# A change to a kernel

A Trainium2 kernel in raw Bass. Each change is traced through the code before it is run; then its result is given, and at the end why.

## The inputs

From the reference program:

~~~python
kernel_name = 'mk_metaformer_d1_conv_nchw1024_r4_c70659'
~~~

The reference program's inputs, by name, type and shape:

~~~text
x: float32 [8, 256, 32, 32]
L0_conv_in_proj_w: float32 [768, 256]
L0_conv_in_proj_b: float32 [768]
L0_conv_dw_w: float32 [256, 1, 3]
L0_conv_dw_b: float32 [256]
L0_conv_dbc_w: float32 [34, 256]
L0_conv_dbc_b: float32 [34]
L0_conv_A_log: float32 [2, 8]
L0_conv_Dparam: float32 [2]
L0_conv_mobius: float32 [2, 4]
L0_conv_out_proj_w: float32 [256, 256]
L0_conv_out_proj_b: float32 [256]
L0_ffn_gate_w: float32 [256, 8]
L0_ffn_gate_b: float32 [8]
L0_ffn_expert_w: float32 [8, 256, 256]
L0_ffn_expert_b: float32 [8, 256]
~~~

## The kernel

This version passes the check below. Parts that the changes do not touch are left out, as marked.

~~~python
from contextlib import ExitStack
import concourse.bass as bass
from concourse import mybir
F32 = mybir.dt.float32
F32R = mybir.dt.float32r
I32 = mybir.dt.int32
U32 = mybir.dt.uint32
ALU = mybir.AluOpType
ACT = mybir.ActivationFunctionType
AX = mybir.AxisListType
P = 128
SUB = 64
BIG = 1e30
GATE_MIN = 0.1
class Signal:
    def __init__(self, sem, per, start):
        self.sem, self.per, self.start = sem, per, start
    def at(self, unit, k):
        return unit * self.per + k + self.start
class Steps:
    def __init__(self, engine, counts, unit):
        self.engine, self.counts, self.unit, self.k = engine, counts, unit, 0
    def did(self, instruction):
        instruction.then_inc(self.counts.sem, 1)
        self.k += 1
    def settle(self):
        self.engine.wait_ge(self.counts.sem, self.counts.at(self.unit, self.k))
    def end(self):
        assert self.k == self.counts.per, (self.k, self.counts.per)
def metaformer(nc, x, in_w, in_b, dw_w, dw_b, dbc_w, dbc_b, a_log, d_par, mobius, out_w, out_b,
               gate_w, gate_b, exp_w, exp_b, out):
    NB, C, H, W = x.shape
    N = H * W
    HEADS, S = a_log.shape
    E = gate_w.shape[1]
    KC = C // P
    NT = N // P
    MI = in_w.shape[0] // P
    GB = 4
    NG = NB // GB
    ST = HEADS * GB
    R = 1 + 2 * S
    RW = P + R
    HALF = N // 2
    TPH = HALF // P
# ... lines 46 to 48 left out
    rows_d = nc.dram_tensor("rows_scratch", (NG * NT, ST, P, RW), F32).ap()
    y_d = nc.dram_tensor("y_scratch", (NG * NT, ST, P, P), F32).ap()
    rg_d = nc.dram_tensor("res_gate_scratch", (NB, P, 2 * KC * N), F32).ap()
    bc_d = nc.dram_tensor("bc_scratch", (2, S * ST, 6, P + SUB), F32).ap()
    with ExitStack() as ctx:
        def sb(name, shape, dt=F32):
            return ctx.enter_context(nc.sbuf_tensor(name, shape, dt))
        def sem(name):
            return ctx.enter_context(nc.semaphore(name))
        counted = []
        SMALL = 8
        def signal(name, per, start=1):
            counted.append(Signal(sem(name), per, start))
            return counted[-1]
# ... lines 63 to 66 left out
        wgate = [sb(f"wgate{v}", [P, KC, E], F32R) for v in "hl"]
# ... lines 68 to 76 left out
        gateb = sb("gateb", [P, E])
        expb = sb("expb", [E, C])
# ... lines 79 to 81 left out
        ident = sb("ident", [P, P])
# ... lines 83 to 85 left out
        before = sb("before", [P, P])
# ... lines 87 to 130 left out
        soft = [sb(f"soft{i}", [P, 3, TPH, E]) for i in range(2)]
        softs = sb("softs", [P, 3, TPH])
        wt = sb("wt", [E, HALF])
        bank = [ctx.enter_context(nc.psum_tensor(f"bank{i}", [P, 512], F32)) for i in range(8)]
        win_raw = xin[:, :, :].rearrange("p k n -> p (k n)")[:, 0:MI * C].rearrange("p (m c) -> p m c", c=C)
        wout_raw = xin[:, :, :].rearrange("p k n -> p (k n)")[:, MI * C:(MI + KC) * C].rearrange("p (m c) -> p m c", c=C)
        wexp_raw = ee[:, :, :].rearrange("p s n -> p (s n)").rearrange("p (j c) -> p j c", c=C)
# ... lines 138 to 143 left out
        ttm = [v.rearrange("p (t c) -> p t c", c=C)
               for v in (xf[:, 0, :], ysb[0][:, :, :].rearrange("p s n -> p (s n)"))]
        xn3 = xf[:, 1, :].rearrange("p (t c) -> p t c", c=C)
        zh, zl = (v[:, :, 0:HALF] for v in (xh, xl))
        rlf = rl[:, :, :].rearrange("p q n -> p (q n)")
        x3h, x3l = ((v[:, :, HALF:2 * HALF],
                     rlf[:, i * KC * HALF:(i + 1) * KC * HALF].rearrange("p (k n) -> p k n", k=KC))
                    for i, v in enumerate((xh, xl)))
        osb = stage[:, :, :].rearrange("p t c -> p (t c)")[:, 0:KC * HALF].rearrange("p (k n) -> p k n", k=KC)
# ... lines 153 to 211 left out
        gathered = [signal(f"gathered{i}", 16 * HEADS * TPH, start=16) for i in range(2)]
        idx3_ready = signal("idx3_ready", 1)
        idx3_step = signal("idx3_step", 3)
        t3_full = [signal(f"t3_full{i}", 3) for i in range(2)]
        t3_free = [signal(f"t3_free{i}", 2) for i in range(2)]
        m3_full = [signal(f"m3_full{i}", 3) for i in range(2)]
        m3_free = [signal(f"m3_free{i}", 3) for i in range(2)]
        r3_full = [signal(f"r3_full{i}", E // 2 + (i < KC)) for i in range(TPH)]
        r3_free = [signal(f"r3_free{i}", E // 2 + (i < KC)) for i in range(TPH)]
        y_gated = signal("y_gated", KC)
        z_ready = signal("z_ready", KC)
        zh_ready = signal("zh_ready", KC)
        zl_ready = signal("zl_ready", KC)
# ... lines 225 to 230 left out
        soft_exp = signal("soft_exp", 1)
        w3_ready = signal("w3_ready", 1)
        out_stored = signal("out_stored", 16)
        dve3 = signal("dve3", 2 * TPH + 1 + 8)
        dve3_ffn = signal("dve3_ffn", TPH * (E // 2))
        block = ctx.enter_context(nc.Block())
        CHUNKS = NG * NT
        A_BANK, B_BANK, SY_BANK = 4, 5, 6
        def bc(ap, axis, n):
            shape = list(ap.shape)
            shape.insert(axis, n)
            return ap.unsqueeze(axis).broadcast_to(shape)
        def part_waits(engine):
            engine.sem_inc(parted, 1)
        def split3(hi_lo_w, hi_lo_x):
            return ((hi_lo_w[0], hi_lo_x[0]), (hi_lo_w[0], hi_lo_x[1]), (hi_lo_w[1], hi_lo_x[0]))
        @block.sync
        def _(sync):
            sync.dma_start(win_raw, in_w.rearrange("(m p) c -> p m c", p=P)).then_inc(win_in, 16)
            sync.dma_start(wout_raw, out_w.rearrange("(m p) c -> p m c", p=P)).then_inc(win_in, 16)
            sync.dma_start(dbcraw[:, :], dbc_w).then_inc(win_in, 16)
            for dst, src in (
                (mob[:, :, :].rearrange("p h q -> p (h q)"), mobius.rearrange("h q -> (h q)").partition_broadcast(P)),
                (inb[:, :], in_b.rearrange("(m p) -> p m", p=P)),
                (dww[:, :, :], dw_w.rearrange("(k p) o t -> p k (o t)", p=P)),
                (dwb[:, :], dw_b.rearrange("(k p) -> p k", p=P)),
                (dbcb[:, :, :].rearrange("p h r -> p (h r)"), dbc_b.partition_broadcast(P)),
                (acol[:, :, :].rearrange("p h s -> p (h s)"), a_log.rearrange("h s -> (h s)").partition_broadcast(P)),
                (gateraw[:, :, :], gate_w.rearrange("(k p) e -> p k e", p=P)),
                (expb[:, :], exp_b),
            ):
                sync.dma_start(dst, src).then_inc(small_in, 16)
            sync.dma_start(wexp_raw, exp_w.rearrange("e (k p) d -> p (e k) d", p=P)).then_inc(wexp_in, 16)
            sync.wait_ge(weights_t, 6)
            with sync.Fori(0, NB) as b:
                sync.wait_ge(tb_full[1].sem, tb_full[1].at(b, 0))
                sync.dma_start(xin[:, :, :], x_v[b]).then_inc(xin_ready.sem, 16)
                sync.wait_ge(gate_ready.sem, gate_ready.at(b, 1))
                sync.dma_start(rg_d[b], rg[:, :, :].rearrange("p k n -> p (k n)")).then_inc(rg_stored.sem, 16)
            sync.wait_ge(scattered.sem, scattered.at(NB, 0))
            with sync.Fori(0, CHUNKS // 2) as u:
                for par in range(2):
                    q = 2 * u + par
                    sync.wait_ge(sy_free[1].sem, sy_free[1].at(q, 0))
                    sync.dma_start(xr[par][:, :, :], rows_d[q].rearrange("s r c -> r s c")).then_inc(
                        xr_ready[par].sem, 16)
                    sync.wait_ge(a_free.sem, a_free.at(q, 2))
                    sync.dma_start(bc_d[par], r6[:, :, :].bitcast(F32)).then_inc(bc_stored.sem, 16)
                    sync.wait_ge(bc_stored.sem, bc_stored.at(q, 16))
                    part_waits(sync)
                    sync.wait_ge(b_full.sem, b_full.at(q, 0))
                    for g in range(4):
                        sync.dma_start(rl[32 * g:32 * g + 6, :, :].bitcast(F32),
                                       bc_d[par, 16 * g:16 * g + 16].rearrange("q r c -> r q c")).then_inc(
                            rl_ready.sem, 16)
                    sync.wait_ge(sy_free[0].sem, sy_free[0].at(q, 2))
                    sync.wait_ge(sy_free[1].sem, sy_free[1].at(q, 2))
                    sync.dma_start(y_d[q].rearrange("s r c -> r s c"), ysb[par][:, :, :]).then_inc(
                        y_stored[par].sem, 16)
            sync.wait_ge(rg_stored.sem, rg_stored.at(NB, 0))
            sync.dma_start(rg[:, :, :].rearrange("p k n -> p (k n)"), rg_d[0]).then_inc(rg3_ready.sem, 16)
            sync.dma_start(xin[:, :, :], x_v[0]).then_inc(x3_ready.sem, 16)
            def batch3(b, ahead):
                if ahead:
                    sync.wait_ge(z_ready.sem, z_ready.at(2 * b + 2, 0))
                    sync.dma_start(rg[:, :, :].rearrange("p k n -> p (k n)"), rg_d[b + 1]).then_inc(
                        rg3_ready.sem, 16)
                    sync.wait_ge(t_ready.sem, t_ready.at(2 * b + 2, 0))
                    sync.dma_start(xin[:, :, :], x_v[b + 1]).then_inc(x3_ready.sem, 16)
                for hf in range(2):
                    for k in range(KC):
                        sync.wait_ge(r3_free[k].sem, r3_free[k].at(2 * b + hf, E // 2 + 1))
                    sync.dma_start(out_v[b, :, :, hf * HALF:(hf + 1) * HALF], osb).then_inc(out_stored.sem, 16)
            with sync.Fori(0, NB - 1) as b:
                batch3(b, True)
            batch3(NB - 1, False)
            sync.wait_ge(out_stored.sem, out_stored.at(2 * NB, 0))
        @block.gpsimd
        def _(pool):
            pool.dma_start(outb[:, :], out_b.rearrange("(k p) -> p k", p=P)).then_inc(scattered.sem, 16)
            pool.dma_start(gateb[:, :], gate_b.partition_broadcast(P)).then_inc(gathered[0].sem, 16)
            pool.dma_start(dpar[:, :], d_par.partition_broadcast(P)).then_inc(gathered[1].sem, 16)
            pool.memset(ident[:, :], 0.0).then_inc(pool_setup, 1)
            for m in (cumu, cuml, before):
                pool.memset(m[:, :], 1.0).then_inc(pool_setup, 1)
# ... lines 316 to 378 left out
            def gather(b, hf):
                pool.wait_ge(idx3_ready.sem, idx3_ready.at(b, 1))
                part_waits(pool)
                for t in range(hf * TPH, (hf + 1) * TPH):
                    for h in range(HEADS):
                        pool.indirect_dma_start(
                            out=xtm[:, t, h * P:(h + 1) * P], out_offset=None,
                            in_=y_d.rearrange("q s r c -> (q s r) c"),
                            in_offset=bass.IndirectOffsetOnAxis(ap=idxu[:, h, t:t + 1], axis=0)).then_inc(
                            gathered[hf].sem, 16)
            def front3(b, hf, ahead):
                v = 2 * b + hf
                cols = slice(hf * HALF, (hf + 1) * HALF)
                for k in range(KC):
                    pool.wait_ge(y_gated.sem, y_gated.at(v, k + 1))
                    pool.tensor_tensor(z[:, k, :], z[:, k, :], rg[:, k, cols], ALU.add).then_inc(z_ready.sem, 1)
                for k in range(KC):
                    pool.wait_ge(zh_ready.sem, zh_ready.at(v, k + 1))
                    pool.tensor_tensor(zl[:, k, :], z[:, k, :], zh[:, k, :].bitcast(F32),
                                       ALU.subtract).then_inc(zl_ready.sem, 1)
                if ahead:
                    gather(b + 1, hf)
            gather(0, 0)
# ... lines 402 to 410 left out
        def _(act):
# ... lines 412 to 416 left out
            act.wait_ge(wexp_in, 16)
            act.activation(wexp[0][:, :, :], wexp_raw, ACT.Copy).then_inc(act_setup, 1)
            act.wait_ge(det_ready, 1)
            act.activation(cx[:, 11, :, 0], cx[:, 10, :, 0], ACT.Sqrt).then_inc(act_setup, 1)
            act.wait_ge(pads_done, 2)
            with act.Fori(0, NB) as b:
                for f in range(4):
                    act.wait_ge(tb_full[f % 2].sem, tb_full[f % 2].at(b, f // 2 + 1))
                    act.activation(xtm[:, 2 * f:2 * f + 2, :].rearrange("p t c -> p (t c)"), bank[f % 2][:, :],
                                   ACT.Copy).then_inc(tb_free[f % 2].sem, 1)
                act.wait_ge(stats_done.sem, stats_done.at(b, 1))
                act.activation(std[:, :], mv[:, :, 1], ACT.Sqrt).then_inc(std_done.sem, 1)
# ... lines 429 to 455 left out
            with act.Fori(0, CHUNKS) as q:
# ... lines 457 to 462 left out
                for i in range(2):
# ... lines 464 to 466 left out
                    act.activation(r6[:, 3 * i:3 * i + 3:2, P:P + SUB],
                                   bc(bank[A_BANK][0:S * ST, P + o:P + o + SUB], 1, 2),
                                   ACT.Copy).then_inc(rows_hi.sem, 1)
                act.wait_ge(args_ready.sem, args_ready.at(q, 1))
                act.activation(args[:, :, :], args[:, :, :], ACT.Exp).then_inc(exp_args.sem, 1)
# ... lines 472 to 474 left out
                act.activation(cwt[:, :], bank[A_BANK][:, 0:P], ACT.Copy)
                act.activation(dec[:, :], bank[A_BANK][:, P:P + 1], ACT.Copy).then_inc(a_free.sem, 1)
                act.wait_ge(dist_ready.sem, dist_ready.at(q, 1))
                act.wait_ge(k_ready.sem, k_ready.at(q, 0))
# ... lines 479 to 484 left out
            def front3(v, par):
                for k in range(KC):
                    act.wait_ge(z_ready.sem, z_ready.at(v, k + 1))
                    act.activation(zh[:, k, :], z[:, k, :], ACT.Copy).then_inc(zh_ready.sem, 1)
                for m in range(KC):
                    act.wait_ge(m3_full[m].sem, m3_full[m].at(v, 1))
                    act.activation(tcm[:, m, :], bank[2 + m][:, :], ACT.Silu,
                                   bias=outb[:, m:m + 1]).then_inc(m3_free[m].sem, 1)
                for f in range(2):
                    act.wait_ge(t3_full[f].sem, t3_full[f].at(v, 2))
                    act.activation(ttm[par][:, 2 * f:2 * f + 2, :].rearrange("p t c -> p (t c)"), bank[f][:, :],
                                   ACT.Copy).then_inc(t3_free[f].sem, 1)
                act.wait_ge(stats3.sem, stats3.at(v, 1))
                act.activation(std[:, 0:TPH], mv[:, 0:TPH, 1], ACT.Sqrt).then_inc(std3.sem, 1)
                for k in range(KC):
                    act.wait_ge(t3_full[k].sem, t3_full[k].at(v, 3))
                    act.activation(x3h[par][:, k, :], bank[k][:, :], ACT.Copy).then_inc(x3h_ready.sem, 1)
                act.wait_ge(soft_in.sem, soft_in.at(v, 1))
                act.activation(soft[par][:, 1], soft[par][:, 0], ACT.Exp).then_inc(soft_exp.sem, 1)
            def step3(v, par, ahead):
                act.wait_ge(m3_full[1].sem, m3_full[1].at(v, 2))
                act.activation(wt[:, :], bank[3][0:E, :], ACT.Copy).then_inc(m3_free[1].sem, 1)
                if ahead:
                    front3(v + 1, 1 - par)
                act.wait_ge(out_stored.sem, out_stored.at(v, 0))
                for k in range(KC):
                    act.wait_ge(r3_full[k].sem, r3_full[k].at(v, E // 2 + 1))
                    act.activation(osb[:, k, :], bank[4 + k][:, :], ACT.Copy).then_inc(r3_free[k].sem, 1)
            front3(0, 0)
            with act.Fori(0, NB - 1) as b:
                step3(2 * b, 0, True)
# ... lines 516 to 519 left out
        def _(pe):
# ... lines 521 to 640 left out
            def transpose_tiles(dst, src):
                for i in range(TPH):
                    last = pe.transpose(dst[:, i * P:(i + 1) * P], src(i), ident[:, :])
                return last
            def y_by_channels(b, hf):
                pe.wait_ge(gathered[hf].sem, gathered[hf].at(b + 1, 0))
                for k in range(KC):
                    pe.wait_ge(t3_free[k].sem, t3_free[k].at(2 * b + hf, 0))
                    transpose_tiles(bank[k], lambda i: xtm[:, TPH * hf + i, k * P:(k + 1) * P]).then_inc(
                        t3_full[k].sem, 1)
            def out_proj(v):
                pe.wait_ge(zl_ready.sem, zl_ready.at(v, KC))
                for m in range(KC):
                    pe.wait_ge(m3_free[m].sem, m3_free[m].at(v, 0))
                    for n, (w, x_) in enumerate(split3(wout, (zh, zl))):
                        for k in range(KC):
                            last = pe.matmul(bank[2 + m][:, :], w[:, k, m * P:(m + 1) * P], x_[:, k, :],
                                             start=(n + k == 0), stop=(n + k == 3))
                    last.then_inc(m3_full[m].sem, 1)
            def t_by_tokens(v):
                pe.wait_ge(t_ready.sem, t_ready.at(v, KC))
                for f in range(2):
                    pe.wait_ge(y_gated.sem, y_gated.at(v, f + 1))
                    for i in range(2):
                        t = 2 * f + i
                        for k in range(KC):
                            last = pe.transpose(bank[f][:, (KC * i + k) * P:(KC * i + k + 1) * P],
                                                tcm[:, k, t * P:(t + 1) * P], ident[:, :])
                    last.then_inc(t3_full[f].sem, 1)
            def normalised_by_channels(v):
                pe.wait_ge(xn3_ready.sem, xn3_ready.at(v, TPH))
                for k in range(KC):
                    pe.wait_ge(t3_free[k].sem, t3_free[k].at(v, 1))
                    transpose_tiles(bank[k], lambda i: xn3[:, i, k * P:(k + 1) * P]).then_inc(t3_full[k].sem, 1)
            def logits(v, par):
                for k in range(KC):
                    pe.wait_ge(t3_free[k].sem, t3_free[k].at(v, 2))
                pe.wait_ge(m3_free[0].sem, m3_free[0].at(v, 1))
                for i in range(TPH):
                    for n, (w, x_) in enumerate(split3(wgate, (x3h[par], x3l[par]))):
                        for k in range(KC):
                            last = pe.matmul(bank[2][:, i * E:(i + 1) * E], x_[:, k, i * P:(i + 1) * P],
                                             w[:, k, :], start=(n + k == 0), stop=(n + k == 3))
                last.then_inc(m3_full[0].sem, 1)
            def weights_by_experts(v, par):
                pe.wait_ge(w3_ready.sem, w3_ready.at(v, 1))
                pe.wait_ge(m3_free[1].sem, m3_free[1].at(v, 1))
                transpose_tiles(bank[3][0:E, :], lambda i: soft[par][:, 2, i, :]).then_inc(m3_full[1].sem, 1)
            def weighted_biases(v):
                pe.wait_ge(m3_free[0].sem, m3_free[0].at(v, 2))
                pe.wait_ge(m3_free[1].sem, m3_free[1].at(v, 2))
                for f in range(2):
                    for i in range(2):
                        t = 2 * f + i
                        last = pe.matmul(bank[2 + f][:, i * C:(i + 1) * C], wt[:, t * P:(t + 1) * P], expb[:, :],
                                         start=True, stop=True)
                    last.then_inc(m3_full[f].sem, 1)
            def experts(v, par, lo, hi):
                for n8 in range(lo, hi):
                    ep, i = divmod(n8, TPH)
                    pe.wait_ge(r3_free[i].sem, r3_free[i].at(v, ep))
                    for n, (w, x_) in enumerate(split3(wexp, (x3h[par], x3l[par]))):
                        for k in range(KC):
                            last = pe.matmul(bank[4 + i][:, :], x_[:, k, i * P:(i + 1) * P],
                                             w[:, 2 * ep * KC + k:2 * ep * KC + k + KC + 1:KC, :],
                                             start=(n + k == 0), stop=(n + k == 3))
                    last.then_inc(r3_full[i].sem, 1)
            def result_by_channels(v, par):
                for k in range(KC):
                    for i in range(TPH):
                        pe.wait_ge(r3_free[i].sem, r3_free[i].at(v, E // 2))
                    transpose_tiles(bank[4 + k], lambda i: ttm[par][:, i, k * P:(k + 1) * P]).then_inc(
                        r3_full[k].sem, 1)
            def step3(b, hf, ahead):
                v, par = 2 * b + hf, hf
                nb, nhf = (b, 1) if hf == 0 else (b + 1, 0)
                if ahead:
                    y_by_channels(nb, nhf)
                experts(v, par, 0, 1)
                weights_by_experts(v, par)
                experts(v, par, 1, 3)
                weighted_biases(v)
                experts(v, par, 3, 4)
                if ahead:
                    out_proj(v + 1)
                experts(v, par, 4, 7)
                if ahead:
                    t_by_tokens(v + 1)
                experts(v, par, 7, 11)
                if ahead:
                    normalised_by_channels(v + 1)
                experts(v, par, 11, 13)
                if ahead:
                    logits(v + 1, 1 - par)
                experts(v, par, 13, 16)
                result_by_channels(v, par)
            y_by_channels(0, 0)
            out_proj(0)
            t_by_tokens(0)
            normalised_by_channels(0)
            logits(0, 0)
            with pe.Fori(0, NB - 1) as b:
                step3(b, 0, True)
                step3(b, 1, True)
            step3(NB - 1, 0, True)
            step3(NB - 1, 1, False)
        @block.vector
        def _(dve):
            own = Steps(dve, dve_setup, 0)
            def tt(out, a, b, op):
                own.did(dve.tensor_tensor(out, a, b, op))
                own.settle()
            def ts(out, a, s1, s2, op0, op1=ALU.bypass):
                own.did(dve.tensor_scalar(out, a, s1, s2, op0, op1))
                own.settle()
# ... lines 756 to 808 left out
            def coef(i):
                return bc(mob[:, :, i], 2, NT)
# ... lines 811 to 1015 left out
            def next_rows(b):
                dve.wait_ge(idx3_ready.sem, idx3_ready.at(b, 1))
                dve.tensor_scalar(batch_no[:, :], batch_no[:, :], 1.0, None, ALU.add).then_inc(idx3_step.sem, 1)
                dve.wait_ge(idx3_step.sem, idx3_step.at(b, 1))
                dve.tensor_scalar(jump[:, :], batch_no[:, :], float(GB), float(NT * ST * P - GB * P), ALU.is_equal,
                                  ALU.mult).then_inc(idx3_step.sem, 1)
                dve.wait_ge(idx3_step.sem, idx3_step.at(b, 2))
                dve.tensor_scalar(idxf[:, :, :], idxf[:, :, :], jump[:, :], float(P), ALU.add, ALU.add).then_inc(
                    idx3_step.sem, 1)
                dve.wait_ge(idx3_step.sem, idx3_step.at(b, 3))
                for hf in range(2):
                    dve.wait_ge(gathered[hf].sem, gathered[hf].at(b + 1, 0))
                dve.tensor_copy(idxu[:, :, :], idxf[:, :, :]).then_inc(idx3_ready.sem, 1)
            def gate_y(b, hf):
                v = 2 * b + hf
                dve.wait_ge(rg3_ready.sem, rg3_ready.at(b, 16))
                dve.wait_ge(zl_ready.sem, zl_ready.at(v, 0))
                for k in range(KC):
                    dve.wait_ge(t3_full[k].sem, t3_full[k].at(v, 1))
                    dve.tensor_tensor(z[:, k, :], bank[k][:, :], rg[:, KC + k, hf * HALF:(hf + 1) * HALF],
                                      ALU.mult).then_inc(y_gated.sem, 1)
            def residual(b, hf):
                v = 2 * b + hf
                dve.wait_ge(x3_ready.sem, x3_ready.at(b, 16))
                for k in range(KC):
                    dve.wait_ge(m3_free[k].sem, m3_free[k].at(v, 1))
                    dve.tensor_tensor(tcm[:, k, :], tcm[:, k, :], xin[:, k, hf * HALF:(hf + 1) * HALF],
                                      ALU.add).then_inc(t_ready.sem, 1)
            def normalise(own, v, par):
                for i in range(TPH):
                    dve.wait_ge(t3_free[i // 2].sem, t3_free[i // 2].at(v, 1))
                    own.did(dve.bn_stats(bst[:, i, :], ttm[par][:, i, :]))
                own.settle()
                part_waits(dve)
                for i in range(TPH):
                    own.did(dve.bn_aggr(mv[:, i, :], bst[:, i, :]))
                own.settle()
                dve.tensor_scalar(mv[:, 0:TPH, 1], mv[:, 0:TPH, 1], eps_t, None, ALU.add).then_inc(stats3.sem, 1)
                dve.wait_ge(std3.sem, std3.at(v, 1))
                own.did(dve.reciprocal(rstd[:, 0:TPH], std[:, 0:TPH]))
                own.settle()
                for i in range(TPH):
                    dve.tensor_scalar(xn3[:, i, :], ttm[par][:, i, :], mv[:, i, 0:1], rstd[:, i:i + 1],
                                      ALU.subtract, ALU.mult).then_inc(xn3_ready.sem, 1)
            def low_part(v, par):
                for k in range(KC):
                    dve.wait_ge(x3h_ready.sem, x3h_ready.at(v, k + 1))
                    dve.tensor_tensor(x3l[par][:, k, :], bank[k][:, :], x3h[par][:, k, :].bitcast(F32),
                                      ALU.subtract).then_inc(t3_free[k].sem, 1)
            def softmax_in(own, v, par):
                sf = soft[par]
                dve.wait_ge(m3_full[0].sem, m3_full[0].at(v, 2))
                dve.tensor_tensor(sf[:, 0], bank[2][:, 0:TPH * E].rearrange("p (t e) -> p t e", e=E),
                                  bc(gateb[:, :], 1, TPH), ALU.add).then_inc(m3_free[0].sem, 1)
                dve.wait_ge(m3_free[0].sem, m3_free[0].at(v, 2))
                own.did(dve.tensor_reduce(softs[:, 0, :], sf[:, 0], AX.X, ALU.max))
                own.settle()
                dve.tensor_tensor(sf[:, 0], sf[:, 0], bc(softs[:, 0, :], 2, E), ALU.subtract).then_inc(
                    soft_in.sem, 1)
            def softmax_out(own, v, par):
                sf = soft[par]
                dve.wait_ge(soft_exp.sem, soft_exp.at(v, 1))
                own.did(dve.tensor_reduce(softs[:, 0, :], sf[:, 1], AX.X, ALU.add))
                own.settle()
                own.did(dve.reciprocal(softs[:, 1, :], softs[:, 0, :]))
                own.settle()
                own.did(dve.tensor_tensor(sf[:, 1], sf[:, 1], bc(softs[:, 1, :], 2, E), ALU.mult))
                own.settle()
                own.did(dve.scalar_tensor_tensor(sf[:, 1], sf[:, 1], GATE_MIN, sf[:, 1], ALU.is_ge, ALU.mult))
                own.settle()
                own.did(dve.tensor_reduce(softs[:, 0, :], sf[:, 1], AX.X, ALU.add))
                own.settle()
                own.did(dve.scalar_tensor_tensor(softs[:, 0, :], softs[:, 0, :], 0.0, softs[:, 0, :],
                                                 ALU.is_equal, ALU.add))
                own.settle()
                own.did(dve.reciprocal(softs[:, 1, :], softs[:, 0, :]))
                own.settle()
                dve.tensor_tensor(sf[:, 2], sf[:, 1], bc(softs[:, 1, :], 2, E), ALU.mult).then_inc(w3_ready.sem, 1)
            def add_biases(v, par):
                for i in range(TPH):
                    dve.wait_ge(r3_free[i].sem, r3_free[i].at(v, 1))
                for f in range(2):
                    tiles = ttm[par][:, 2 * f:2 * f + 2, :].rearrange("p t c -> p (t c)")
                    dve.wait_ge(m3_full[f].sem, m3_full[f].at(v, 3))
                    dve.tensor_tensor(tiles, tiles, bank[2 + f][:, :], ALU.add).then_inc(m3_free[f].sem, 1)
            def add_experts(v, par, pair):
                units = [divmod(n8, TPH) for n8 in (2 * pair, 2 * pair + 1)]
                for ep, i in units:
                    dve.wait_ge(r3_full[i].sem, r3_full[i].at(v, ep + 1))
                    if ep:
                        dve.wait_ge(r3_free[i].sem, r3_free[i].at(v, ep))
                    if ep == 1 and i % 2 == 0:
                        dve.wait_ge(m3_free[i // 2].sem, m3_free[i // 2].at(v, 3))
                    dve.scalar_tensor_tensor(ttm[par][:, i, :], bank[4 + i][:, 0:C],
                                             soft[par][:, 2, i, 2 * ep:2 * ep + 1], ttm[par][:, i, :],
                                             ALU.mult, ALU.add).then_inc(dve3_ffn.sem, 1)
                for n, (ep, i) in enumerate(units):
                    dve.wait_ge(dve3_ffn.sem, dve3_ffn.at(v, 2 * pair + n + 1))
                    dve.scalar_tensor_tensor(ttm[par][:, i, :], bank[4 + i][:, C:2 * C],
                                             soft[par][:, 2, i, 2 * ep + 1:2 * ep + 2], ttm[par][:, i, :],
                                             ALU.mult, ALU.add).then_inc(r3_free[i].sem, 1)
            def step3(b, hf, ahead, rows_ahead):
                v, par = 2 * b + hf, hf
                nb, nhf = (b, 1) if hf == 0 else (b + 1, 0)
                own = Steps(dve, dve3, v + 1)
                dve.wait_ge(w3_ready.sem, w3_ready.at(v, 1))
                add_experts(v, par, 0)
                if ahead:
                    gate_y(nb, nhf)
                add_experts(v, par, 1)
                add_biases(v, par)
                if rows_ahead:
                    next_rows(nb)
                add_experts(v, par, 2)
                if ahead:
                    residual(nb, nhf)
                add_experts(v, par, 3)
                if ahead:
                    normalise(own, v + 1, 1 - par)
                add_experts(v, par, 4)
                add_experts(v, par, 5)
                if ahead:
                    low_part(v + 1, 1 - par)
                add_experts(v, par, 6)
                if ahead:
                    softmax_in(own, v + 1, 1 - par)
                add_experts(v, par, 7)
                if ahead:
                    softmax_out(own, v + 1, 1 - par)
                    own.end()
            own = Steps(dve, dve3, 0)
            gate_y(0, 0)
            next_rows(0)
            residual(0, 0)
            normalise(own, 0, 0)
            low_part(0, 0)
            softmax_in(own, 0, 0)
            softmax_out(own, 0, 0)
            own.end()
            with dve.Fori(0, NB - 1) as b:
                step3(b, 0, True, False)
# ... lines 1157 to 1159 left out
_INS = ['x', 'L0_conv_in_proj_w', 'L0_conv_in_proj_b', 'L0_conv_dw_w', 'L0_conv_dw_b', 'L0_conv_dbc_w',
        'L0_conv_dbc_b', 'L0_conv_A_log', 'L0_conv_Dparam', 'L0_conv_mobius', 'L0_conv_out_proj_w',
        'L0_conv_out_proj_b', 'L0_ffn_gate_w', 'L0_ffn_gate_b', 'L0_ffn_expert_w', 'L0_ffn_expert_b']
def kernel(**inputs):
# ... lines 1164 to 1169 left out
    for name in _INS:
        a = _np.ascontiguousarray(inputs[name])
        arrays[f"in_{name}"] = a
        args.append(nc.dram_tensor(f"in_{name}", a.shape, _mybir.dt.from_np(a.dtype), kind="ExternalInput").ap())
    out = nc.dram_tensor("out_0", inputs["x"].shape, _mybir.dt.float32, kind="ExternalOutput").ap()
# ... lines 1175 to 1178 left out
~~~

## The check

Each version is built for the chip and then run in the instruction-level simulator with its race detector on. The run must end, and the outputs must be finite and agree with the reference within bounds. A version can fail by a data race, a semaphore race, a deadlock, NaN or inf, wrong values, a read of memory that it has not written, or a refusal by the build. The simulator fills memory that was never written with NaN and refuses most reads of bytes that still belong to an earlier tile. The race detector takes semaphore waits and drains, with what follows from them, as order. Queue order serves between TensorE's matmuls and transposes, except in the row-tile case below; on another engine it does not order a compute instruction's write after an earlier compute instruction's read, whatever the distance. It also counts as data races, when nothing orders them, two engines on one PSUM bank and 32-partition quadrant, reads included; two matmuls from different row tiles of one tiling mode into one bank and quadrant; and two Pool instructions in which different Q7 cores both read or both write the same 16 partitions, the cores being counted from each operand's start partition. A wait on an engine's compute instruction covers its earlier compute instructions. Most reads of SBUF or PSUM bytes last written under another tensor's name are refused, padding included.

## Change 1, to the kernel above

~~~diff
--- before.py
+++ after.py
@@ -131,6 +131,7 @@
         soft = [sb(f"soft{i}", [P, 3, TPH, E]) for i in range(2)]
         softs = sb("softs", [P, 3, TPH])
         wt = sb("wt", [E, HALF])
+        lgt = sb("lgt", [E, HALF])
         bank = [ctx.enter_context(nc.psum_tensor(f"bank{i}", [P, 512], F32)) for i in range(8)]
         win_raw = xin[:, :, :].rearrange("p k n -> p (k n)")[:, 0:MI * C].rearrange("p (m c) -> p m c", c=C)
         wout_raw = xin[:, :, :].rearrange("p k n -> p (k n)")[:, MI * C:(MI + KC) * C].rearrange("p (m c) -> p m c", c=C)
@@ -212,12 +213,21 @@
         gathered = [signal(f"gathered{i}", 16 * HEADS * TPH, start=16) for i in range(2)]
         idx3_ready = signal("idx3_ready", 1)
         idx3_step = signal("idx3_step", 3)
-        t3_full = [signal(f"t3_full{i}", 3) for i in range(2)]
-        t3_free = [signal(f"t3_free{i}", 2) for i in range(2)]
-        m3_full = [signal(f"m3_full{i}", 3) for i in range(2)]
-        m3_free = [signal(f"m3_free{i}", 3) for i in range(2)]
-        r3_full = [signal(f"r3_full{i}", E // 2 + (i < KC)) for i in range(TPH)]
-        r3_free = [signal(f"r3_free{i}", E // 2 + (i < KC)) for i in range(TPH)]
+        res_full = [signal(f"res_full{i}", 1) for i in range(2)]
+        res_free = [signal(f"res_free{i}", 1) for i in range(2)]
+        y_full = [signal(f"y_full{i}", 1) for i in range(2)]
+        wt_full = signal("wt_full", 1)
+        wt_ready = signal("wt_ready", 1)
+        bias_full = [signal(f"bias_full{i}", 1) for i in range(2)]
+        bias_added = [signal(f"bias_added{i}", 1) for i in range(2)]
+        t_full = [signal(f"t_full{i}", 1) for i in range(2)]
+        t_copied = [signal(f"t_copied{i}", 1) for i in range(2)]
+        xn_full = [signal(f"xn_full{i}", 1) for i in range(2)]
+        x3l_ready = [signal(f"x3l_ready{i}", 1) for i in range(2)]
+        m3_full = [signal(f"m3_full{i}", 2) for i in range(2)]
+        m3_free = [signal(f"m3_free{i}", 2) for i in range(2)]
+        r3_full = [signal(f"r3_full{i}", E // 2) for i in range(TPH)]
+        r3_free = [signal(f"r3_free{i}", E // 2) for i in range(TPH)]
         y_gated = signal("y_gated", KC)
         z_ready = signal("z_ready", KC)
         zh_ready = signal("zh_ready", KC)
@@ -231,7 +241,8 @@
         soft_exp = signal("soft_exp", 1)
         w3_ready = signal("w3_ready", 1)
         out_stored = signal("out_stored", 16)
-        dve3 = signal("dve3", 2 * TPH + 1 + 8)
+        dve3_soft = signal("dve3_soft", 7)
+        dve3 = signal("dve3", 2 * TPH + 2)
         dve3_ffn = signal("dve3_ffn", TPH * (E // 2))
         block = ctx.enter_context(nc.Block())
         CHUNKS = NG * NT
@@ -299,7 +310,7 @@
                     sync.dma_start(xin[:, :, :], x_v[b + 1]).then_inc(x3_ready.sem, 16)
                 for hf in range(2):
                     for k in range(KC):
-                        sync.wait_ge(r3_free[k].sem, r3_free[k].at(2 * b + hf, E // 2 + 1))
+                        sync.wait_ge(res_free[k].sem, res_free[k].at(2 * b + hf, 1))
                     sync.dma_start(out_v[b, :, :, hf * HALF:(hf + 1) * HALF], osb).then_inc(out_stored.sem, 16)
             with sync.Fori(0, NB - 1) as b:
                 batch3(b, True)
@@ -392,10 +403,6 @@
                 for k in range(KC):
                     pool.wait_ge(y_gated.sem, y_gated.at(v, k + 1))
                     pool.tensor_tensor(z[:, k, :], z[:, k, :], rg[:, k, cols], ALU.add).then_inc(z_ready.sem, 1)
-                for k in range(KC):
-                    pool.wait_ge(zh_ready.sem, zh_ready.at(v, k + 1))
-                    pool.tensor_tensor(zl[:, k, :], z[:, k, :], zh[:, k, :].bitcast(F32),
-                                       ALU.subtract).then_inc(zl_ready.sem, 1)
                 if ahead:
                     gather(b + 1, hf)
             gather(0, 0)
@@ -491,25 +498,27 @@
                     act.activation(tcm[:, m, :], bank[2 + m][:, :], ACT.Silu,
                                    bias=outb[:, m:m + 1]).then_inc(m3_free[m].sem, 1)
                 for f in range(2):
-                    act.wait_ge(t3_full[f].sem, t3_full[f].at(v, 2))
+                    act.wait_ge(t_full[f].sem, t_full[f].at(v, 1))
                     act.activation(ttm[par][:, 2 * f:2 * f + 2, :].rearrange("p t c -> p (t c)"), bank[f][:, :],
-                                   ACT.Copy).then_inc(t3_free[f].sem, 1)
+                                   ACT.Copy).then_inc(t_copied[f].sem, 1)
                 act.wait_ge(stats3.sem, stats3.at(v, 1))
                 act.activation(std[:, 0:TPH], mv[:, 0:TPH, 1], ACT.Sqrt).then_inc(std3.sem, 1)
                 for k in range(KC):
-                    act.wait_ge(t3_full[k].sem, t3_full[k].at(v, 3))
+                    act.wait_ge(xn_full[k].sem, xn_full[k].at(v, 1))
                     act.activation(x3h[par][:, k, :], bank[k][:, :], ACT.Copy).then_inc(x3h_ready.sem, 1)
+                act.wait_ge(m3_full[0].sem, m3_full[0].at(v, 2))
+                act.activation(lgt[:, :], bank[2][0:E, :], ACT.Copy).then_inc(m3_free[0].sem, 1)
                 act.wait_ge(soft_in.sem, soft_in.at(v, 1))
                 act.activation(soft[par][:, 1], soft[par][:, 0], ACT.Exp).then_inc(soft_exp.sem, 1)
             def step3(v, par, ahead):
-                act.wait_ge(m3_full[1].sem, m3_full[1].at(v, 2))
-                act.activation(wt[:, :], bank[3][0:E, :], ACT.Copy).then_inc(m3_free[1].sem, 1)
+                act.wait_ge(wt_full.sem, wt_full.at(v, 1))
+                act.activation(wt[:, :], bank[1][0:E, :], ACT.Copy).then_inc(wt_ready.sem, 1)
                 if ahead:
                     front3(v + 1, 1 - par)
                 act.wait_ge(out_stored.sem, out_stored.at(v, 0))
                 for k in range(KC):
-                    act.wait_ge(r3_full[k].sem, r3_full[k].at(v, E // 2 + 1))
-                    act.activation(osb[:, k, :], bank[4 + k][:, :], ACT.Copy).then_inc(r3_free[k].sem, 1)
+                    act.wait_ge(res_full[k].sem, res_full[k].at(v, 1))
+                    act.activation(osb[:, k, :], bank[k][:, :], ACT.Copy).then_inc(res_free[k].sem, 1)
             front3(0, 0)
             with act.Fori(0, NB - 1) as b:
                 step3(2 * b, 0, True)
@@ -642,12 +651,13 @@
                 for i in range(TPH):
                     last = pe.transpose(dst[:, i * P:(i + 1) * P], src(i), ident[:, :])
                 return last
-            def y_by_channels(b, hf):
+            def y_by_channels(b, hf, result_before=False):
                 pe.wait_ge(gathered[hf].sem, gathered[hf].at(b + 1, 0))
                 for k in range(KC):
-                    pe.wait_ge(t3_free[k].sem, t3_free[k].at(2 * b + hf, 0))
+                    if result_before:
+                        pe.wait_ge(res_free[k].sem, res_free[k].at(2 * b + hf - 1, 0))
                     transpose_tiles(bank[k], lambda i: xtm[:, TPH * hf + i, k * P:(k + 1) * P]).then_inc(
-                        t3_full[k].sem, 1)
+                        y_full[k].sem, 1)
             def out_proj(v):
                 pe.wait_ge(zl_ready.sem, zl_ready.at(v, KC))
                 for m in range(KC):
@@ -661,40 +671,51 @@
                 pe.wait_ge(t_ready.sem, t_ready.at(v, KC))
                 for f in range(2):
                     pe.wait_ge(y_gated.sem, y_gated.at(v, f + 1))
+                    pe.wait_ge(bias_added[f].sem, bias_added[f].at(v, 0))
                     for i in range(2):
                         t = 2 * f + i
                         for k in range(KC):
                             last = pe.transpose(bank[f][:, (KC * i + k) * P:(KC * i + k + 1) * P],
                                                 tcm[:, k, t * P:(t + 1) * P], ident[:, :])
-                    last.then_inc(t3_full[f].sem, 1)
+                    last.then_inc(t_full[f].sem, 1)
             def normalised_by_channels(v):
                 pe.wait_ge(xn3_ready.sem, xn3_ready.at(v, TPH))
                 for k in range(KC):
-                    pe.wait_ge(t3_free[k].sem, t3_free[k].at(v, 1))
-                    transpose_tiles(bank[k], lambda i: xn3[:, i, k * P:(k + 1) * P]).then_inc(t3_full[k].sem, 1)
+                    pe.wait_ge(t_copied[k].sem, t_copied[k].at(v, 1))
+                    transpose_tiles(bank[k], lambda i: xn3[:, i, k * P:(k + 1) * P]).then_inc(xn_full[k].sem, 1)
             def logits(v, par):
                 for k in range(KC):
-                    pe.wait_ge(t3_free[k].sem, t3_free[k].at(v, 2))
+                    pe.wait_ge(x3l_ready[k].sem, x3l_ready[k].at(v, 1))
                 pe.wait_ge(m3_free[0].sem, m3_free[0].at(v, 1))
+                for n, (w, x_) in enumerate(split3(wgate, (x3h[par], x3l[par]))):
+                    for k in range(KC):
+                        last = pe.matmul(bank[2][0:E, :], w[:, k, :], x_[:, k, :], start=(n + k == 0),
+                                         stop=(n + k == 3))
+                last.then_inc(m3_full[0].sem, 1)
+            def logits_by_tokens(v):
+                pe.wait_ge(m3_free[0].sem, m3_free[0].at(v, 2))
+                pe.wait_ge(m3_free[1].sem, m3_free[1].at(v, 1))
+                part_waits(pe)
                 for i in range(TPH):
-                    for n, (w, x_) in enumerate(split3(wgate, (x3h[par], x3l[par]))):
-                        for k in range(KC):
-                            last = pe.matmul(bank[2][:, i * E:(i + 1) * E], x_[:, k, i * P:(i + 1) * P],
-                                             w[:, k, :], start=(n + k == 0), stop=(n + k == 3))
-                last.then_inc(m3_full[0].sem, 1)
-            def weights_by_experts(v, par):
+                    last = pe.transpose(bank[3][:, i * E:(i + 1) * E], lgt[:, i * P:(i + 1) * P], ident[0:E, 0:E])
+                last.then_inc(m3_full[1].sem, 1)
+            def weights_by_experts(v, par, ahead):
                 pe.wait_ge(w3_ready.sem, w3_ready.at(v, 1))
-                pe.wait_ge(m3_free[1].sem, m3_free[1].at(v, 1))
-                transpose_tiles(bank[3][0:E, :], lambda i: soft[par][:, 2, i, :]).then_inc(m3_full[1].sem, 1)
+                pe.wait_ge(x3l_ready[1].sem, x3l_ready[1].at(v, 1))
+                if ahead:
+                    pe.wait_ge(y_gated.sem, y_gated.at(v + 1, KC))
+                else:
+                    pe.wait_ge(res_free[1].sem, res_free[1].at(v, 0))
+                    pe.wait_ge(res_free[0].sem, res_free[0].at(v, 0))
+                transpose_tiles(bank[1][0:E, :], lambda i: soft[par][:, 2, i, :]).then_inc(wt_full.sem, 1)
             def weighted_biases(v):
-                pe.wait_ge(m3_free[0].sem, m3_free[0].at(v, 2))
-                pe.wait_ge(m3_free[1].sem, m3_free[1].at(v, 2))
+                pe.wait_ge(wt_ready.sem, wt_ready.at(v, 1))
                 for f in range(2):
                     for i in range(2):
                         t = 2 * f + i
-                        last = pe.matmul(bank[2 + f][:, i * C:(i + 1) * C], wt[:, t * P:(t + 1) * P], expb[:, :],
+                        last = pe.matmul(bank[f][:, i * C:(i + 1) * C], wt[:, t * P:(t + 1) * P], expb[:, :],
                                          start=True, stop=True)
-                    last.then_inc(m3_full[f].sem, 1)
+                    last.then_inc(bias_full[f].sem, 1)
             def experts(v, par, lo, hi):
                 for n8 in range(lo, hi):
                     ep, i = divmod(n8, TPH)
@@ -705,45 +726,53 @@
                                              w[:, 2 * ep * KC + k:2 * ep * KC + k + KC + 1:KC, :],
                                              start=(n + k == 0), stop=(n + k == 3))
                     last.then_inc(r3_full[i].sem, 1)
-            def result_by_channels(v, par):
-                for k in range(KC):
-                    for i in range(TPH):
-                        pe.wait_ge(r3_free[i].sem, r3_free[i].at(v, E // 2))
-                    transpose_tiles(bank[4 + k], lambda i: ttm[par][:, i, k * P:(k + 1) * P]).then_inc(
-                        r3_full[k].sem, 1)
-            def step3(b, hf, ahead):
+            def result_by_channels(v, par, ahead):
+                for i in range(TPH):
+                    pe.wait_ge(r3_free[i].sem, r3_free[i].at(v, E // 2))
+                for k in range(KC):
+                    if ahead:
+                        pe.wait_ge(x3l_ready[k].sem, x3l_ready[k].at(v + 1, 1))
+                    transpose_tiles(bank[k], lambda i: ttm[par][:, i, k * P:(k + 1) * P]).then_inc(
+                        res_full[k].sem, 1)
+            def step3(b, hf, ahead, y_ahead):
                 v, par = 2 * b + hf, hf
-                nb, nhf = (b, 1) if hf == 0 else (b + 1, 0)
-                if ahead:
-                    y_by_channels(nb, nhf)
-                experts(v, par, 0, 1)
-                weights_by_experts(v, par)
-                experts(v, par, 1, 3)
+                nxt = 1 - par
+                experts(v, par, 2, 4)
+                weights_by_experts(v, par, ahead)
+                experts(v, par, 4, 5)
                 weighted_biases(v)
-                experts(v, par, 3, 4)
+                experts(v, par, 5, 6)
                 if ahead:
                     out_proj(v + 1)
-                experts(v, par, 4, 7)
+                experts(v, par, 6, 9)
                 if ahead:
                     t_by_tokens(v + 1)
-                experts(v, par, 7, 11)
+                experts(v, par, 9, 14)
                 if ahead:
                     normalised_by_channels(v + 1)
-                experts(v, par, 11, 13)
-                if ahead:
-                    logits(v + 1, 1 - par)
-                experts(v, par, 13, 16)
-                result_by_channels(v, par)
+                experts(v, par, 14, 16)
+                if ahead:
+                    logits(v + 1, nxt)
+                    experts(v + 1, nxt, 0, 1)
+                    logits_by_tokens(v + 1)
+                    experts(v + 1, nxt, 1, 2)
+                result_by_channels(v, par, ahead)
+                if y_ahead:
+                    y_by_channels(b + 1, hf, True)
             y_by_channels(0, 0)
             out_proj(0)
             t_by_tokens(0)
             normalised_by_channels(0)
             logits(0, 0)
+            experts(0, 0, 0, 1)
+            logits_by_tokens(0)
+            experts(0, 0, 1, 2)
+            y_by_channels(0, 1)
             with pe.Fori(0, NB - 1) as b:
-                step3(b, 0, True)
-                step3(b, 1, True)
-            step3(NB - 1, 0, True)
-            step3(NB - 1, 1, False)
+                step3(b, 0, True, True)
+                step3(b, 1, True, True)
+            step3(NB - 1, 0, True, False)
+            step3(NB - 1, 1, False, False)
         @block.vector
         def _(dve):
             own = Steps(dve, dve_setup, 0)
@@ -1031,9 +1060,14 @@
                 dve.wait_ge(rg3_ready.sem, rg3_ready.at(b, 16))
                 dve.wait_ge(zl_ready.sem, zl_ready.at(v, 0))
                 for k in range(KC):
-                    dve.wait_ge(t3_full[k].sem, t3_full[k].at(v, 1))
+                    dve.wait_ge(y_full[k].sem, y_full[k].at(v, 1))
                     dve.tensor_tensor(z[:, k, :], bank[k][:, :], rg[:, KC + k, hf * HALF:(hf + 1) * HALF],
                                       ALU.mult).then_inc(y_gated.sem, 1)
+            def low_z(v):
+                for k in range(KC):
+                    dve.wait_ge(zh_ready.sem, zh_ready.at(v, k + 1))
+                    dve.tensor_tensor(zl[:, k, :], z[:, k, :], zh[:, k, :].bitcast(F32),
+                                      ALU.subtract).then_inc(zl_ready.sem, 1)
             def residual(b, hf):
                 v = 2 * b + hf
                 dve.wait_ge(x3_ready.sem, x3_ready.at(b, 16))
@@ -1043,7 +1077,7 @@
                                       ALU.add).then_inc(t_ready.sem, 1)
             def normalise(own, v, par):
                 for i in range(TPH):
-                    dve.wait_ge(t3_free[i // 2].sem, t3_free[i // 2].at(v, 1))
+                    dve.wait_ge(t_copied[i // 2].sem, t_copied[i // 2].at(v, 1))
                     own.did(dve.bn_stats(bst[:, i, :], ttm[par][:, i, :]))
                 own.settle()
                 part_waits(dve)
@@ -1061,13 +1095,13 @@
                 for k in range(KC):
                     dve.wait_ge(x3h_ready.sem, x3h_ready.at(v, k + 1))
                     dve.tensor_tensor(x3l[par][:, k, :], bank[k][:, :], x3h[par][:, k, :].bitcast(F32),
-                                      ALU.subtract).then_inc(t3_free[k].sem, 1)
+                                      ALU.subtract).then_inc(x3l_ready[k].sem, 1)
             def softmax_in(own, v, par):
                 sf = soft[par]
-                dve.wait_ge(m3_full[0].sem, m3_full[0].at(v, 2))
-                dve.tensor_tensor(sf[:, 0], bank[2][:, 0:TPH * E].rearrange("p (t e) -> p t e", e=E),
-                                  bc(gateb[:, :], 1, TPH), ALU.add).then_inc(m3_free[0].sem, 1)
-                dve.wait_ge(m3_free[0].sem, m3_free[0].at(v, 2))
+                dve.wait_ge(m3_full[1].sem, m3_full[1].at(v, 2))
+                dve.tensor_tensor(sf[:, 0], bank[3][:, 0:TPH * E].rearrange("p (t e) -> p t e", e=E),
+                                  bc(gateb[:, :], 1, TPH), ALU.add).then_inc(m3_free[1].sem, 1)
+                dve.wait_ge(m3_free[1].sem, m3_free[1].at(v, 2))
                 own.did(dve.tensor_reduce(softs[:, 0, :], sf[:, 0], AX.X, ALU.max))
                 own.settle()
                 dve.tensor_tensor(sf[:, 0], sf[:, 0], bc(softs[:, 0, :], 2, E), ALU.subtract).then_inc(
@@ -1093,19 +1127,19 @@
                 dve.tensor_tensor(sf[:, 2], sf[:, 1], bc(softs[:, 1, :], 2, E), ALU.mult).then_inc(w3_ready.sem, 1)
             def add_biases(v, par):
                 for i in range(TPH):
-                    dve.wait_ge(r3_free[i].sem, r3_free[i].at(v, 1))
+                    dve.wait_ge(r3_free[i].sem, r3_free[i].at(v, 1 + (i < 2)))
                 for f in range(2):
                     tiles = ttm[par][:, 2 * f:2 * f + 2, :].rearrange("p t c -> p (t c)")
-                    dve.wait_ge(m3_full[f].sem, m3_full[f].at(v, 3))
-                    dve.tensor_tensor(tiles, tiles, bank[2 + f][:, :], ALU.add).then_inc(m3_free[f].sem, 1)
+                    dve.wait_ge(bias_full[f].sem, bias_full[f].at(v, 1))
+                    dve.tensor_tensor(tiles, tiles, bank[f][:, :], ALU.add).then_inc(bias_added[f].sem, 1)
             def add_experts(v, par, pair):
                 units = [divmod(n8, TPH) for n8 in (2 * pair, 2 * pair + 1)]
                 for ep, i in units:
                     dve.wait_ge(r3_full[i].sem, r3_full[i].at(v, ep + 1))
                     if ep:
                         dve.wait_ge(r3_free[i].sem, r3_free[i].at(v, ep))
-                    if ep == 1 and i % 2 == 0:
-                        dve.wait_ge(m3_free[i // 2].sem, m3_free[i // 2].at(v, 3))
+                    if pair in (3, 4) and i % 2 == 0:
+                        dve.wait_ge(bias_added[i // 2].sem, bias_added[i // 2].at(v, 1))
                     dve.scalar_tensor_tensor(ttm[par][:, i, :], bank[4 + i][:, 0:C],
                                              soft[par][:, 2, i, 2 * ep:2 * ep + 1], ttm[par][:, i, :],
                                              ALU.mult, ALU.add).then_inc(dve3_ffn.sem, 1)
@@ -1117,40 +1151,41 @@
             def step3(b, hf, ahead, rows_ahead):
                 v, par = 2 * b + hf, hf
                 nb, nhf = (b, 1) if hf == 0 else (b + 1, 0)
+                softmax_out(Steps(dve, dve3_soft, v), v, par)
+                dve.wait_ge(w3_ready.sem, w3_ready.at(v, 1))
                 own = Steps(dve, dve3, v + 1)
-                dve.wait_ge(w3_ready.sem, w3_ready.at(v, 1))
+                if ahead:
+                    gate_y(nb, nhf)
                 add_experts(v, par, 0)
-                if ahead:
-                    gate_y(nb, nhf)
                 add_experts(v, par, 1)
-                add_biases(v, par)
+                if ahead:
+                    low_z(v + 1)
                 if rows_ahead:
                     next_rows(nb)
                 add_experts(v, par, 2)
+                add_biases(v, par)
+                add_experts(v, par, 3)
                 if ahead:
                     residual(nb, nhf)
-                add_experts(v, par, 3)
+                add_experts(v, par, 4)
                 if ahead:
                     normalise(own, v + 1, 1 - par)
-                add_experts(v, par, 4)
                 add_experts(v, par, 5)
+                add_experts(v, par, 6)
                 if ahead:
                     low_part(v + 1, 1 - par)
-                add_experts(v, par, 6)
+                add_experts(v, par, 7)
                 if ahead:
                     softmax_in(own, v + 1, 1 - par)
-                add_experts(v, par, 7)
-                if ahead:
-                    softmax_out(own, v + 1, 1 - par)
                     own.end()
             own = Steps(dve, dve3, 0)
             gate_y(0, 0)
+            low_z(0)
             next_rows(0)
             residual(0, 0)
             normalise(own, 0, 0)
             low_part(0, 0)
             softmax_in(own, 0, 0)
-            softmax_out(own, 0, 0)
             own.end()
             with dve.Fori(0, NB - 1) as b:
                 step3(b, 0, True, False)
~~~

### Trace

1. The hunks, in order.
   - New SBUF `lgt` [E, HALF].
   - `t3_*` is split into `res_*`, `y_full`, `wt_*`, `bias_*`, `t_full`, `t_copied`, `xn_full` and `x3l_ready`. `m3_*` goes to 2 per unit, `r3_*` to E//2.
   - `dve3` is cut, and `dve3_soft` is new.
   - sync waits on `res_free`.
   - Pool loses the `zl` subtract.
   - ACT waits are renamed, the `lgt` copy is added, `wt` is read from bank 1, and the result from banks 0/1.
   - PE: result, weights and biases move to banks 0/1; logits go expert-major in bank 2, then are transposed into bank 3; units 0 and 1 of the next v are issued early.
   - DVE gains `low_z`, `softmax_out` moves to the start of a step, and the biases move after pair 2.

2. Numbers: the slices give KC=2, C=256, HALF=512, TPH=4. `experts(..., 14, 16)` gives 16 units, so E=8. `at(v,k)` is `v*per+k+start`, with `start` 1 by default and the preset increment for it in left-out lines. `lgt` costs 2 KiB per partition. The total cannot be formed from the printed lines.

3. Do the counts match? `m3_full[0]` gets `out_proj` and `logits`; `m3_full[1]` gets `out_proj` and `logits_by_tokens`. `m3_free[0]` gets Silu and the `lgt` copy; `m3_free[1]` gets Silu and the gate-bias add. Each is 2. `dve3` per unit is 4 bn_stats + 4 bn_aggr + reciprocal + reduce max = 10 = `2 * TPH + 2`, so `own.end()` holds. `softmax_out` does 7 counted steps, matching `dve3_soft`, used with unit v for v = 0, 1, ... in order. Each r3 signal gets four increments per v.

4. New operands. `pe.matmul(bank[2][0:E, :], w[:, k, :], x_[:, k, :])` has lhsT [128,8], rhs [128,512] and out [8,512] fp32, which is one bank. The transpose has in [8,128], `ident[0:E, 0:E]` and out [128,8]: legal, and it writes all 32 columns that `softmax_in` reads. ACT reading PSUM into `lgt` is legal, and it writes all of `lgt` before `m3_free[0].at(v, 2)`. Each expert-major sum uses `start` at n=k=0 and `stop` at n=2, k=1; `first_mm` clears bank 2 once only, with no other group open there. K is 8 in the transposes and 128 in `out_proj`, all from row 0, so no second row tile of one mode arises in bank 3.

5. Is `lgt` overwritten while PE reads it? ACT's copy for v+1 waits `m3_full[0].at(v+1, 2)`, incremented by PE's `logits(v+1)`, which stands behind `logits_by_tokens(v)`; a wait on an engine's compute instruction covers its earlier compute instructions. No overlap remains.

6. Banks 0/1 through step v=0. `y(1)` is written in the prologue after `logits(0)` waited on both `x3l_ready[k].at(0,1)`, so DVE's `low_part` reads are over. DVE's `gate_y(1)` reads it. `weights_by_experts(0)` waits `y_gated.at(1, KC)` before writing bank 1. ACT copies `wt`; `weighted_biases` waits `wt_ready.at(0,1)`, and bank 0 is covered by the same y_gated wait. `t_by_tokens(1)` waits `bias_added[f].at(1,0)`, which is 2, reached after unit 0's add. `normalised` waits `t_copied[k].at(1,1)`. `result(0)` waits `x3l_ready[k].at(1,1)`. `y(2)` waits `res_free[k].at(2*1+0-1, 0)` = at(1,0) = 2, reached when ACT has copied result 0.

7. Last trip, v=2NB-1. There is no y to wait for; the `else` branch waits `res_free[1]` and `res_free[0]` at(v,0), the copies of result v-1, before weights and biases write. Then `result` waits all `r3_free[i].at(v, 4)`; those DVE increments follow the bias reads. For v=2NB-2, `y(2NB-1)` was written at the end of `step3(NB-2, 1)`. Both ends are covered.

8. Deadlock in a middle step? DVE order: softmax_out(v), gate_y(v+1), pairs 0, 1, low_z(v+1), rows, pair 2, biases, pair 3, residual, pair 4, normalise, pairs 5, 6, low_part, pair 7, softmax_in.
   - Pair 0 uses units 0 and 1, issued in the previous step; pair 1 uses 2 and 3, issued first in this one.
   - `weights` needs w3_ready and gate_y, both without this step's PE work.
   - low_z needs `zh(v+1)`, which ACT does after `wt(v)`; `weights` precedes it on PE.
   - Pair 2 needs unit 5, behind `weighted_biases`, which waits only on `wt_ready`.
   - out_proj needs low_z, which is behind pair 1 only.
   - Pair 3 needs unit 7, and residual needs Silu, behind out_proj. t_by_tokens stands after unit 8 and needs residual.
   - Pair 4 needs unit 9, after t_by_tokens. normalise needs t_copied. Units 10 to 13 wait on pairs 3 and 4 only.
   - normalised needs normalise; units 14 and 15 need pair 5. logits needs low_part, behind pair 6 (units 12, 13).

   The chain runs on without a cycle.

9. The tail of that step. Unit 0 of v+1 waits `r3_free[0].at(v+1,0)`, met by pair 6. `logits_by_tokens` needs ACT's `lgt`, which stands before Exp. softmax_in follows pair 7, Exp follows, and ACT then takes result v, which PE issues without needing Exp. softmax_out(v+1) waits on Exp only. sync: `rg` for b+1 waits z of 2b+1, gated in step 2b; `xin` waits t of 2b+1, also in step 2b, before result 2b. So the store of 2b and `out_stored` are reached.

10. Gathers. `y(2b+hf+2)` needs gather(b+1, hf), which Pool issues after `y_gated` of 2b+hf and `next_rows(b)`. `next_rows(b+1)` at v=2b+1 needs gather(b+1,1), released by gate_y(2b+1) one step before. Is `xtm` overwritten early now that Pool skips `zh_ready`? Pool still waits y_gated for both k, after PE's transposes of that half. Pool's opening gathers beyond `gather(0, 0)` are left out.

11. `zl` moves to DVE. Does `low_z(v+1)` race with PE reading `zl` of v? It waits `zh_ready.at(v+1, k+1)`; ACT had waited `m3_full[m].at(v,1)` for both m, after out_proj(v). `z` is overwritten by gate_y only after `zl_ready.at(v,0)`, which covers ACT's and DVE's reads. Pool's add precedes `zh`. The first `zl` write at v=0 follows PE, DVE, Pool and ACT through y_full, y_gated, z_ready and zh_ready.

12. DVE writes after its own reads. Pair 0 rewrites `ttm` tiles that the xn3 step read: low_part waited on ACT, which waited on PE, which waited `xn3_ready.at(v, TPH)`. The biases rewrite all tiles after `r3_free[i].at(v, 1 + (i < 2))`: units 0 to 5 give 2, 2, 1, 1. Pair 3 (i=2, 3) waits `bias_added[1]` and pair 4 (i=0, 1) waits `bias_added[0]`. `soft[par][:, 2]` is rewritten two steps on, after later r3_free waits and bias_full. `softs[:, 0]` is rewritten by softmax_out after soft_exp, which follows its reader. Each closes on a wait.

13. ACT rewrites `ttm[1 - par]` after `t_full` of v+1, which PE increments behind result v-1. `x3h[1 - par]` follows `xn_full` of v+1, behind the experts of v-1. `wt` is rewritten after the next `wt_full`, behind the bias matmuls. The two parities stay apart.

14. Weighing. No printed line yields a fault. The riskiest new access is PE's reuse of banks 0/1 for y of v+2 right after the result, closed by `pe.wait_ge(res_free[k].sem, res_free[k].at(2 * b + hf - 1, 0))`. What remains open is space and semaphore totals in left-out lines. The forecast is a pass.

Verdict before the run: it passes the check (chance of passing: 80 in 100).

### Result

The version passed the check.

## Why change 1 passed

A near version failed with a data race:

~~~text
PsumBankConflict: PSUM bank conflict (core 0): PE WRITE(bank1) and the earlier Activation READ(bank1) both use PSUM bank 1, partitions 0-31, and nothing orders them: the earlier instruction is Activation instruction #880 and engine PE is only synchronized with Activation instructions through #878.
Prior Instruction I-1057 : ACT Activation wait:S[res_full1]>=16 out=[dt.float32@stage_set+512:[[2320, 128], [1, 512]]] in=[dt.float32@bank1_set:[[512, 128], [1, 512]], 0, 1, 0] func=ActivationFunctionType.Copy  update:S[res_free1]++1
[cut]
~~~

From that version to this one:

~~~diff
--- before.py
+++ after.py
@@ -696,4 +696,5 @@
                 pe.wait_ge(m3_free[0].sem, m3_free[0].at(v, 2))
                 pe.wait_ge(m3_free[1].sem, m3_free[1].at(v, 1))
+                part_waits(pe)
                 for i in range(TPH):
                     last = pe.transpose(bank[3][:, i * E:(i + 1) * E], lgt[:, i * P:(i + 1) * P], ident[0:E, 0:E])
@@ -704,4 +705,7 @@
                 if ahead:
                     pe.wait_ge(y_gated.sem, y_gated.at(v + 1, KC))
+                else:
+                    pe.wait_ge(res_free[1].sem, res_free[1].at(v, 0))
+                    pe.wait_ge(res_free[0].sem, res_free[0].at(v, 0))
                 transpose_tiles(bank[1][0:E, :], lambda i: soft[par][:, 2, i, :]).then_inc(wt_full.sem, 1)
             def weighted_biases(v):
~~~

The easiest place to break was the last unit, v = 2·NB−1. There `ahead` is false, and `y_ahead` was already false in the step before, so no `y_by_channels` and no `gate_y` stands between ACT's copy of result v−1 out of banks 0/1 and PE's next write there. In the other steps that copy is covered: `y_by_channels(b + 1, hf, True)` at the end of the step before waits on `res_free`, for v = 2·NB−2 too; v = 0 has no earlier result.

The passing version adds, in the `else` branch, `res_free[1]` and `res_free[0]` at `(v, 0)`. That count is reached once v results have been copied, so the copy of result v−1 is complete before `transpose_tiles(bank[1][0:E, :], ...)` and before `weighted_biases`, which writes bank 0 too.

The near version lacks those two lines. Its message names PE's write of `bank1` against ACT's read with `wait:S[res_full1]` and `update:S[res_free1]`, which is the `osb` copy; PE was synchronized with ACT only through #878, the copy being #880. The PE instruction is not printed, but the transpose into `bank[1][0:E, :]` is the likely one. The rule, in the task's check and the PSUM page, is that two engines on one bank and quadrant must be ordered, reads included.

On a chip. No chip run of this version is shown, and a pass in the simulator leaves that open.

The trace in hindsight. The forecast was right. Step 7 decided it: it names the `else` branch and says the two waits cover the copies of result v-1 before weights and biases write. Step 14 ranked a different access first, the reuse of the banks for y of v+2, although the near version broke at the last unit that step 7 had closed. No step that bears on the outcome is false; step 1 is loose, since `wt_*` and `bias_*` come out of `m3_*` and `res_*` out of `r3_*`, not out of `t3_*`. The pass settles the doubts about space and semaphore totals that step 14 left open. Steps 2 and 10 touch left-out lines, for the SBUF sum, the preset increment and Pool's opening gathers; the run bears these out together, not one by one.

To carry over. When a PSUM bank gets a new use in a pipelined loop, take the last trip separately and find the wait that orders the earlier engine's read once the look-ahead waits drop out.
